# A change to a kernel

A Trainium2 kernel in raw Bass. Each change is traced through the code before it is run; then its result is given, and at the end why.

## The inputs

The reference program's inputs, by name, type and shape:

~~~text
x: float32 [64, 64, 128]
ctx_1024: float32 [64, 64, 128]
g_xattn: float32 [2]
g_ffn: float32 [2]
L0_xattn_Wq: float32 [128, 128]
L0_xattn_Wk: float32 [128, 128]
L0_xattn_Wv: float32 [128, 128]
L0_xattn_Wo: float32 [128, 128]
L0_ffn_ln1_w: float32 [2, 128]
L0_ffn_ln1_b: float32 [2, 128]
L0_ffn_ln2_w: float32 [2, 128]
L0_ffn_ln2_b: float32 [2, 128]
L0_ffn_wq: float32 [2, 128, 128]
L0_ffn_wk: float32 [2, 128, 128]
L0_ffn_wv: float32 [2, 128, 128]
L0_ffn_wo: float32 [2, 128, 128]
L0_ffn_bq: float32 [2, 128]
L0_ffn_bk: float32 [2, 128]
L0_ffn_bv: float32 [2, 128]
L0_ffn_bo: float32 [2, 128]
L0_ffn_gate_w: float32 [2, 128, 8]
L0_ffn_gate_b: float32 [2, 8]
L0_ffn_e_w1: float32 [2, 8, 128, 512]
L0_ffn_e_b1: float32 [2, 8, 512]
L0_ffn_e_w2: float32 [2, 8, 512, 128]
L0_ffn_e_b2: float32 [2, 8, 128]
L1_xattn_Wi_w: float32 [8, 384]
L1_xattn_Wi_b: float32 [8]
L1_xattn_Wf_w: float32 [8, 384]
L1_xattn_Wf_b: float32 [8]
L1_xattn_gn_w: float32 [128]
L1_xattn_gn_b: float32 [128]
L1_ffn_weight_int8: int8 [128, 128]
L1_ffn_weight_scale: float32 [128, 1]
L1_ffn_bias: float32 [128]
~~~

## The kernel

This version passes the check below. Parts that the changes do not touch are left out, as marked.

~~~python
from contextlib import ExitStack
import concourse.bass as bass
from concourse import mybir
P = 128
NSEQ, SEQ, D = 64, 64, 128
TOK = NSEQ * SEQ
NT = TOK // P
SPT = P // SEQ
HEADS, HD = 16, 8
MH, MHD = 8, 16
NE, DFF = 8, 512
CH = DFF // P
BLK = 512
NB = TOK // BLK
# ... lines 15 to 21 stand in the diff
CHT = NT // NCH
QW = QT * P
TURN = P
NTURN = (2 * TOK + (TURN - 1) * NE) // TURN
# ... lines 26 to 37 left out
GROUP = 8
NGROUP = NT // GROUP
LEAD = GROUP + 7
# ... lines 41 to 50 left out
def seen(eng, sem, value):
    if isinstance(value, int) and value <= 0:
        return
    eng.wait_ge(sem, value)
def capped(value, most):
    return min(value, most) if isinstance(value, int) else value
# ... lines 57 to 77 left out
def straight(steps, hooks=(), n=NT):
    hooks = dict(hooks)
    for i in range(n + max(step[0] for step in steps)):
        if i in hooks:
            hooks[i]()
        for step in steps:
            t = i - step[0]
            if 0 <= t < n:
                step[1](t, t % 2, *(t % buffers for buffers in step[2:]))
def later(steps, lag):
    return [(step[0] + lag,) + tuple(step[1:]) for step in steps if step]
def chained(eng, segments, hooks=(), n=NT, unroll=4):
# ... lines 90 to 93 left out
    def at(i):
# ... lines 95 to 112 left out
    for seg in range(len(segments)):
        stop = seg * n + head + (SEAM if seg else 0)
        while i < stop:
            at(i)
# ... lines 117 to 120 left out
    while i < n * len(segments) + max(lags):
        at(i)
        i += 1
def build(nc, A, out):
    with ExitStack() as ctx:
        def sb(name, shape, dt=F32):
            return ctx.enter_context(nc.sbuf_tensor(name, shape, dt))
# ... lines 128 to 151 left out
        rowb = sb("rowb", [P, 5 * D + 20])
        tg = sb("tg", [P, 4])
        coef = sb("coef", [P, 4])
# ... lines 155 to 164 stand in the diff
        block_ones = sb("block_ones", [P, P])
        block_tri = sb("block_tri", [P, P])
        delta = sb("delta", [P, MH, SEQ])
# ... lines 168 to 172 left out
        before = sb("before", [NSEQ, NSEQ])
# ... lines 174 to 188 left out
        xcts = sb("xcts", [P, 2, 2, P])
        xts, cts = xcts[:, :, 0, :], xcts[:, :, 1, :]
        ctx_in = sb("ctx_in", [P, 2, D])
# ... lines 192 to 199 stand in the diff
        rowmax = sb("rowmax", [P, 2, HEADS])
        work = sb("work", [P, 2 * CH * BLK])
        wraw = work[:, 2048:2560].rearrange("p (k d) -> p k d", k=4)
        hx = work[:, 0:2 * BLK].rearrange("p (b n) -> p b n", b=2)
        onehot_b = work[:, :].rearrange("p (b j n) -> p b j n", b=4, n=P)
        tw1s = work[:, 0:2 * DFF].rearrange("p (b n) -> p b n", b=2)
# ... lines 206 to 212 stand in the diff
        shifted = work[:, 0:2048].rearrange("p (b n) -> p b n", b=2)
        probs = work[:, 2048:4096].rearrange("p (b n) -> p b n", b=2)
        w1s = work[:, 0:2 * DFF].rearrange("p (b n) -> p b n", b=2)
# ... lines 216 to 220 left out
        recip = sb("recip", [P, 2, HEADS])
# ... lines 222 to 285 left out
        ps_s = psum("ps_s", 1024)
# ... lines 287 to 289 left out
        ps_a = psum("ps_a", 512)
        ps_v = psum("ps_v", 512)
        x_d = nc.dram_tensor("x_rows", (TOK, D), F32, kind="Internal").ap()
        y_d = nc.dram_tensor("y_rows", (YROWS, D), F32, kind="Internal").ap()
        ps_s3 = ps_s[:, :].rearrange("p (r n) -> p r n", r=2)
        names = """weights_loaded b2b_loaded ffn_w_loaded pool_const setup_t setup_copied dve_setup
        bn_done stat_link vare_ready std_ready rstd_ready xn_ready xt_ready xts_ready ctx_used
        scores_begun proj_ready k_ready qk_ready kbd_ready vbd_ready scores_ready max_ready shifted_ready probs_ready
        pt_ready pts_ready yt_ready yts_ready o_ready recip_ready y_ready outp_ready x_updated bias_added
        pre_tr pre_sb logits_ps logits_sb route_link route_exp mask_ready rank_ps slot_link onehots_ready inv_used rows_known xa_stored turn_tr turn_x turn_w1 turn_w2 turn_hid turn_gelu turn_out turn_y first_added xg0_loaded xg1_loaded xg2_loaded xg3_loaded y0_stored y1_stored y2_stored y3_stored hmean_ready seqlog_ready
        place_ps place_link tables_ready w1s_ready w2s_ready hs_ready quad_hid quad_gelu quad_out quad_added
        rows_ps rows_added
        xg_tr cg_tr xg_sb cg_sb gates_ps gates_sb gate_link gexp_ready gln_ready
        csum_ps avec_ready adiag_ready a_ready d_ready ctil_ready qcopy_ready col_ready sum_ready cent_ready sqsum_ready gained negmd_ready emd_ready
        vb16_ready gn_link square_ready gve_ready gstd_ready nbias_ready late_loaded x0_loaded x1_loaded x2_loaded x3_loaded inner_ready stats_done first_done second_done biased fin_link qb_ready amax_ready amrow_ps
        amrow_done scale_ps scale_ready q8_ready q8t_ps q8t_ready acc8_ready o1_ready o3_ready xb_ready
        ctx0_loaded ctx1_loaded dup0_loaded dup1_loaded out0_stored out1_stored """
        S = {n: sem(n) for n in names.split()}
# ... lines 308 to 320 left out
        ATT = {"x": 0, 0: NT, 1: 2 * NT, "m": 3 * NT}
        TB = {"x": 0, 0: NT, 1: 2 * NT}
        UPD = {"x": 0, 0: NT, 1: 2 * NT, "m": 3 * NT}
        NCHUNK = 4
        CHUNK = NT // NCHUNK
        x_v = A["x"].rearrange("(t s) i d -> (s i) t d", s=SPT)
        ctx_v = A["ctx_1024"].rearrange("(t s) i d -> t (s i) d", s=SPT)
        ctxd_v = A["ctx_1024"].rearrange("(t s) i d -> t i s d", s=SPT)
        out_v = out.rearrange("(u v s) i d -> u (s i) v d", v=QT, s=SPT)
# ... lines 330 to 352 left out
        for name, at in row_loads:
# ... lines 354 to 361 left out
        for name, at in (("g_xattn", R_G), ("g_ffn", R_G + 2)):
# ... lines 363 to 380 left out
        def _(sp):
# ... lines 382 to 385 left out
            def late_loads():
                for dst, src in small_loads:
                    sp.dma_start(dst, src).then_inc(S["late_loaded"], 16)
                sp.dma_start(b2b[:, :, :], A["L0_ffn_e_b2"][0:1, :, :].to_broadcast([P, NE, D])
                             ).then_inc(S["b2b_loaded"], 16)
            def ctx_load(base):
                def fn(t, par):
                    if isinstance(t, int) and t == 2:
                        late_loads()
                    seen(sp, S["ctx_used"], base + t - 1)
                    sp.dma_start(ctx_in[:, par, :], ctx_v[bass.ds(t, 1), :, :].rearrange("a p d -> p (a d)")
                                 ).then_inc(ctx_loaded[par], 16)
# ... lines 398 to 437 left out
        def _(pool):
            n = [0]
            def fresh(ins):
                n[0] += 1
                ins.then_inc(S["pool_const"], 1)
                pool.wait_ge(S["pool_const"], n[0])
            def select(ap, pattern, base, mult, cmp=ALU.is_ge, fill=0.0):
                fresh(pool.affine_select(out=ap, in_=ap, compare_op=cmp, fill=fill, base=base,
                                         pattern=pattern, channel_multiplier=mult))
            fresh(pool.memset(ident[:, :], 0.0))
            select(ident[:, :], [[-1, P]], 0, 1, ALU.not_equal, 1.0)
            fresh(pool.memset(ones_row[:, :], 1.0))
            CONSTS.append(n[0])
            def head_mask(buf, hh, hd, width, rows_):
                for part_no in range(P // rows_):
                    part = buf[part_no * rows_:(part_no + 1) * rows_, :, :]
                    fresh(pool.memset(part, 1.0))
                    select(part, [[-hd, hh], [0, width]], 0, 1)
                    select(part, [[hd, hh], [0, width]], hd - 1, -1)
            fresh(pool.memset(vst[:, :, :, :, :, :], 0.0))
            for half in range(2):
# ... lines 459 to 468 stand in the diff
                    select(part, [[0, 8], [-1, SEQ]], 0, 1, ALU.is_ge, NEG)
                fresh(pool.memset(ones_b[:, :], 1.0))
                fresh(pool.memset(lower[:, :], 1.0))
                select(lower[:, :], [[1, P]], -1, -1)
                fresh(pool.iota(col_no[:, :], pattern=[[1, P]], base=0, channel_multiplier=0,
                                allow_small_or_imprecise_dtypes=True))
                fresh(pool.iota(turn_col[:, :], pattern=[[1, NTURN]], base=0, channel_multiplier=0,
                                allow_small_or_imprecise_dtypes=True))
                fresh(pool.iota(row_no[:, :], pattern=[[P, NT]], base=0, channel_multiplier=1,
                                allow_small_or_imprecise_dtypes=True))
                fresh(pool.iota(turn_no[:, :, :], pattern=[[1, NTURN], [0, NE]], base=0, channel_multiplier=0,
                                allow_small_or_imprecise_dtypes=True))
                fresh(pool.memset(sum_a[:, :, :], 0.0))
                fresh(pool.memset(sum_b[:, :, :], 0.0))
                fresh(pool.iota(iota8[:, :, :], pattern=[[0, NT], [1, NE]], base=0, channel_multiplier=0,
                                allow_small_or_imprecise_dtypes=True))
                fresh(pool.memset(upto_a[:, :], 0.0))
                fresh(pool.memset(upto_b[:, :], 0.0))
                CONSTS.append(n[0])
            def other_constants():
                fresh(pool.memset(magic[:, :], -MAGIC))
                head_mask(kmask4, 4, MHD, SEQ, 4 * MHD)
                fresh(pool.memset(vmask16[:, :, :], 0.0))
                v = vmask16[:, :, :].rearrange("p (n g) d -> p n g d", g=2)
                for half in range(2):
                    fresh(pool.memset(v[half * 64:(half + 1) * 64, :, half, :], 1.0))
                fresh(pool.memset(vbd16[:, :, :, :, :], 1.0))
                for half in range(2):
                    for par in range(2):
                        v = vbd16[half * 64:(half + 1) * 64, par, :, :, MHD:MHD + 1].rearrange(
                            "p s (n g) o -> p s n g o", g=2)[:, :, :, 1 - half, :]
                        fresh(pool.memset(v, 0.0))
                fresh(pool.memset(block_ones[:, :], 0.0))
                fresh(pool.memset(block_tri[:, :], 0.0))
                fresh(pool.memset(delta[:, :, :], 0.0))
                for half in range(2):
                    a, b = half * 64, (half + 1) * 64
                    fresh(pool.memset(block_ones[a:b, a:b], 1.0))
                    fresh(pool.memset(block_tri[a:b, a:b], 1.0))
                    select(block_tri[a:b, a:b], [[1, 64]], 0, -1)
                    select(delta[a:b, :, :], [[0, MH], [-1, SEQ]], 0, 1, ALU.not_equal, 1.0)
                fresh(pool.memset(before[:, :], 1.0))
                select(before[:, :], [[1, NSEQ]], -1, -1)
                fresh(pool.memset(ones_seq[:, :], 1.0))
                fresh(pool.iota(place_no[:, :], pattern=[[1, PLACES]], base=0, channel_multiplier=0,
                                allow_small_or_imprecise_dtypes=True))
                fresh(pool.iota(pair_no[:, :, :], pattern=[[1, NQUAD], [0, NE]], base=0, channel_multiplier=0,
                                allow_small_or_imprecise_dtypes=True))
                fresh(pool.iota(dump_col[:, :], pattern=[[0, NQUAD], [SEQ, QUAD]], base=TOK, channel_multiplier=0,
                                allow_small_or_imprecise_dtypes=True))
                fresh(pool.iota(col_off[:, :], pattern=[[0, NQUAD], [-SEQ, QUAD]], base=-TOK, channel_multiplier=SEQ,
                                allow_small_or_imprecise_dtypes=True))
                fresh(pool.memset(inner_all[:, TOK:TOK + QN], 0.0))
                fresh(pool.memset(h_all[:, TOK:TOK + QN], 0.0))
                CONSTS.append(n[0])
# ... lines 524 to 534 stand in the diff
                    if l == 0:
                        pool.wait_ge(S["inner_ready"], t + 1)
                    else:
                        pool.wait_ge(S["xn_ready"], SELF1 + t + 1)
                    pool.tensor_tensor(tile(inner, t), tile(inner, t), obias[:, l, :], ALU.add
                                       ).then_inc(S["bias_added"], 1)
                return fn
# ... lines 542 to 546 left out
            def fetch(t, par):
                seen(pool, S["second_done"], t - RING + 1)
                for c, dst in enumerate((y_first, y_second)):
                    pool.indirect_dma_start(tile(dst, t), None, y_d, bass.IndirectOffsetOnAxis(slot_of[:, c, t:t + 1], 0)
                                            ).then_inc(fetched[t % RING], 16)
            routing_constants()
            chained(pool, [[(2, kbd_step(ATT["x"])), None], [(2, kbd_step(ATT[0])), (4, bias_step(0))]])
# ... lines 554 to 561 left out
            straight(later([(2, kbd_step(ATT[1])), (3, bias_step(1))], LEAD) + [(0, fetch)])
            def second_weights(t, par):
                seen(pool, S["quad_out"], t - 1)
                e = pool.value_load(expert_of[0:1, bass.ds(t, 1)], min_val=0, max_val=NE - 1)
                pool.tensor_copy(w2s[:, par, :].unsqueeze(1), w2[:, bass.ds(e, 1), :, :].rearrange("p e c d -> p e (c d)")
# ... lines 567 to 577 left out
            def query_copy(t, par):
                seen(pool, S["scores_ready"], ATT["m"] + t - 1)
                pool.tensor_copy(qts[:, par, :], h_t[:, bass.ds(t * P, P)]).then_inc(S["qcopy_ready"], 1)
            def vbd16_step(t, par):
                pool.wait_ge(dup_loaded[par], arrived(t, par, 32))
                seen(pool, S["o_ready"], ATT["m"] + t - 1)
# ... lines 584 to 586 left out
            def adiag_step(t, par):
                seen(pool, S["a_ready"], t - 1)
                pool.tensor_tensor(adiag[:, par, :, :],
                                   avec[:, bass.ds(t, 1), :].rearrange("p a h -> p (a h)").unsqueeze(2).to_broadcast([P, MH, SEQ]),
# ... lines 591 to 612 left out
        def _(act):
            for dst, src in first_loads:
                act.dma_start(dst, src).then_inc(S["weights_loaded"], 16)
            k = [0]
            def copied(dst, src):
                k[0] += 1
                act.wait_ge(S["setup_t"], k[0])
                nc.scalar.copy(dst, src).then_inc(S["setup_copied"], 1)
# ... lines 621 to 624 left out
            def take_over(t):
# ... lines 626 to 630 left out
                for dst, src in moves.get(t, ()):
                    nc.scalar.copy(dst, src).then_inc(S["setup_copied"], 1)
            def evac_t(base, l, vk, both):
                def fn(t, par):
                    act.wait_ge(S["xt_ready"], TB[base] + t + 1)
                    if vk is None:
                        if isinstance(t, int):
                            take_over(t)
                        i = nc.scalar.copy(xcts[:, par, :, :].rearrange("p a k -> p (a k)"), ps_x[:, 0:2 * P])
                    else:
                        i = nc.scalar.activation(xts[:, par, :], ps_x[:, 0:P], ACT.Identity,
                                                 bias=vec(vk + 1, l), scale=vec(vk, l))
                    i.then_inc(S["xts_ready"], 1)
                return fn
            def evac_qkv(base, l):
                def fn(t, par, slot):
                    act.wait_ge(S["proj_ready"], ATT[base] + t + 1)
                    seen(act, S["scores_ready"], ATT[base] + t - 1)
                    dst = kts[:, par, :, :].rearrange("p s k -> p (s k)")
                    if l is None:
                        nc.scalar.copy(dst, ps_a[:, P:2 * P]).then_inc(S["k_ready"], 1)
                    else:
                        nc.scalar.activation(dst, ps_a[:, P:2 * P], ACT.Identity, bias=vec(5, l)
                                             ).then_inc(S["k_ready"], 1)
                    if l is None:
                        nc.scalar.copy(qts[:, par, :], ps_a[:, 0:P]).then_inc(S["qk_ready"], 1)
                    else:
                        nc.scalar.activation(qts[:, par, :], ps_a[:, 0:P], ACT.Identity, bias=vec(4, l)
                                             ).then_inc(S["qk_ready"], 1)
                    for g in range(2):
                        h_ = slice(64 * g, 64 * g + 64)
                        i = nc.scalar.copy(vst[h_, slot, :, :, g, 0:HD],
                                           ps_a[h_, 2 * P:3 * P].rearrange("p (s j d) -> p s j d", s=SPT, d=HD))
                    i.then_inc(S["vbd_ready"], 1)
                return fn
            def exp_step(base):
                def fn(t, par):
                    act.wait_ge(S["shifted_ready"], ATT[base] + t + 1)
                    nc.scalar.activation(probs[:, par, :], shifted[:, par, :], ACT.Exp, scale=HD ** -0.5
                                         ).then_inc(S["probs_ready"], 1)
                return fn
            def evac_pt(base):
                def fn(t, par):
                    act.wait_ge(S["pt_ready"], ATT[base] + t + 1)
                    nc.scalar.copy(probs_t[:, par, :], ps_t[:, :]).then_inc(S["pts_ready"], 1)
                return fn
            def evac_yt(base):
                def fn(t, par):
                    act.wait_ge(S["yt_ready"], ATT[base] + t + 1)
                    nc.scalar.copy(yts[:, par, :], ps_v[:, P:2 * P]).then_inc(S["yts_ready"], 1)
                return fn
            def inner_step(t, par):
                nc.scalar.activation(tile(inner, t), tile(x_res, t), ACT.Identity, bias=nbias[:, bass.ds(t, 1)],
                                     scale=rstd[:, bass.ds(t, 1)]).then_inc(S["inner_ready"], 1)
# ... lines 685 to 688 left out
            def pre_affine(g):
                act.wait_ge(S["pre_tr"], g + 1)
                seen(act, S["logits_ps"], g - 1)
                nc.scalar.activation(hx[:, g % 2, :], (ps_x, ps_a)[g % 2][:, :], ACT.Identity, bias=vec(3, 0),
                                     scale=vec(2, 0)).then_inc(S["pre_sb"], 1)
            def seq_affine(g):
                act.wait_ge(S["pre_tr"], NB + g + 1)
                nc.scalar.activation(h_t[:, g * BLK:(g + 1) * BLK], (ps_x, ps_a)[g % 2][:, :], ACT.Identity,
                                     bias=vec(3, 1), scale=vec(2, 1)).then_inc(S["pre_sb"], 1)
            def turn_affine(t, par):
                act.wait_ge(S["turn_tr"], t + 1)
                nc.scalar.activation(txs[:, par, :], (ps_x, ps_a)[par][:, 0:TURN], ACT.Identity, bias=vec(3, 0),
                                     scale=vec(2, 0)).then_inc(S["turn_x"], 1)
# ... lines 702 to 723 left out
            def normalise(t, par):
# ... lines 725 to 727 left out
                nc.scalar.activation(xn[:, par, :], tile(inner, t), ACT.Identity, bias=nbias[:, t:t + 1],
                                     scale=rstd[:, t:t + 1]).then_inc(S["xn_ready"], 1)
# ... lines 730 to 764 left out
            def keys(t, par):
# ... lines 766 to 769 left out
                i.then_inc(S["kbd_ready"], 1)
            def decay_exp(t, par):
                act.wait_ge(S["shifted_ready"], ATT["m"] + t + 1)
                seen(act, S["ctil_ready"], t - 1)
                nc.scalar.activation(probs[:, par, 0:512], shifted[:, par, 0:512], ACT.Exp).then_inc(S["d_ready"], 1)
            def evac_ctil(t, par):
                act.wait_ge(S["pt_ready"], ATT["m"] + t + 1)
                nc.scalar.copy(probs_t[:, par, 0:512], (ps_a, ps_x)[par][:, :]).then_inc(S["pts_ready"], 1)
            def copy_col(t, par):
                act.wait_ge(S["o_ready"], ATT["m"] + t + 1)
                o = (ps_o, ps_v)[par][:, 0:MH * (MHD + 1)].rearrange("p (h d) -> p h d", h=MH)
                nc.scalar.copy(norm_col[:, bass.ds(t, 1), :].rearrange("p a h -> p (a h)").unsqueeze(2), o[:, :, MHD:MHD + 1]
# ... lines 782 to 789 left out
            nc.scalar.activation(csum[:, :, :], csum[:, :, :], ACT.Exp, scale=-1.0).then_inc(S["emd_ready"], 1)
            act.wait_ge(S["gve_ready"], 1)
            nc.scalar.activation(gtmp[:, :, :], lsig[:, :, :], ACT.Sqrt, scale=1.0 / MHD).then_inc(S["gstd_ready"], 1)
            row_std(CH_NORM1)
            act.wait_ge(S["nbias_ready"], 2 + NGROUP + 1)
            for t in range(NT):
                nc.scalar.activation(tile(inner, t), tile(x_res, t), ACT.Identity, bias=nbias[:, t:t + 1],
                                     scale=rstd[:, t:t + 1]).then_inc(S["xn_ready"], 1)
# ... lines 798 to 810 left out
        def _(pe):
            pe.wait_ge(S["pool_const"], CONSTS[0])
            pe.wait_ge(S["weights_loaded"], 16 * len(first_loads))
            def mm(o, a, b, start=True, stop=True):
                return nc.tensor.matmul(o, a, b, start=start, stop=stop, skip_group_check=True)
# ... lines 816 to 818 left out
            mm(ps_v[:, 0:20], ones_row[:, :], rows[:, 512:532]).then_inc(S["setup_t"], 1)
            pe.wait_ge(S["setup_copied"], 2)
            def setup_piece(t):
                seat = ps_x[:, 2 * P:4 * P]
                if t == 3:
                    pe.wait_ge(S["dve_setup"], 2)
                    nc.tensor.transpose(seat[:, 0:78], vecs[:, :], ident[0:78, 0:78])
                    mm(seat[:, 80:96], wg_raw[:, 0, :], ident[0:16, 0:16])
                    mm(seat[:, 96:112], wg_raw[:, 1, :], ident[0:16, 0:16], True, False)
                    mm(seat[:, 96:112], wg_raw[:, 2, :], ident[0:16, 0:16], False, True)
                    nc.tensor.transpose(seat[:, P:2 * P], w8f[:, :], ident[:, :])
                elif t in (4, 5):
                    mm(seat, ones_row[:, :], rows[:, (t - 4) * 256:(t - 3) * 256])
                elif t == 6:
                    for l in range(LAYERS):
                        mm(seat[:, l * D:(l + 1) * D], vec(6, l).to_broadcast([P, P]), wself[:, l, 3, :], True, False)
                        mm(seat[:, l * D:(l + 1) * D], ones_row[:, :], rows[:, R_BO + l * D:R_BO + (l + 1) * D],
# ... lines 836 to 841 stand in the diff
            def transposes(base, nbase):
                def fn(t, par):
# ... lines 844 to 849 stand in the diff
                w = (lambda k: wx[:, k, :]) if l is None else (lambda k: wself[:, l, k, :])
                def fn(t, par):
                    pe.wait_ge(S["xts_ready"], TB[base] + t + 1)
                    src = xts[:, par, :] if l is not None else cts[:, par, :]
                    mm(ps_a[:, P:2 * P], w(1), src)
                    mm(ps_a[:, 0:P], w(0), xts[:, par, :])
                    wv = w(2).rearrange("p (j g d) -> p g j d", g=2, d=HD)
                    for s in range(SPT):
                        for g in range(2):
                            at = 2 * P + s * SEQ
                            i = mm(ps_a[64 * g:64 * g + 64, at:at + SEQ].rearrange("p (j d) -> p j d", d=HD),
# ... lines 861 to 882 stand in the diff
                    pe.wait_ge(S["probs_ready"], ATT[base] + t + 1)
                    for j in range(HEADS // 2):
                        i = nc.tensor.transpose(ps_t[:, j * P:(j + 1) * P], probs[:, par, j * P:(j + 1) * P], ident[:, :])
                    i.then_inc(S["pt_ready"], 1)
                return fn
            def weigh(base):
                def fn(t, par, slot):
                    pe.wait_ge(S["pts_ready"], ATT[base] + t + 1)
                    for j in range(HEADS // 2):
                        for s in range(SPT):
                            i = mm(ps_o[64 * s:64 * s + 64, j * 2 * (HD + 1):(j + 1) * 2 * (HD + 1)],
                                   probs_t[:, par, j * P + s * SEQ:j * P + (s + 1) * SEQ],
                                   vst[:, slot, s, j, :, :].rearrange("p g d -> p (g d)"))
                    i.then_inc(S["o_ready"], 1)
                return fn
            def transpose_y(base):
                def fn(t, par):
                    pe.wait_ge(S["y_ready"], ATT[base] + t + 1)
                    nc.tensor.transpose(ps_v[:, P:2 * P], y[:, par, :], ident[:, :]).then_inc(S["yt_ready"], 1)
                return fn
            def out_project(base, l):
                def fn(t, par):
                    pe.wait_ge(S["yts_ready"], ATT[base] + t + 1)
                    mm(ps_v[:, 0:D], yts[:, par, :], wx[:, 3, :] if l is None else wself[:, l, 3, :]
                       ).then_inc(S["outp_ready"], 1)
# ... lines 908 to 916 stand in the diff
                for q in range(SUB):
                    i = nc.tensor.transpose((ps_x, ps_a)[g % 2][:, q * P:(q + 1) * P], tile(h_t, g * SUB + q), ident[:, :])
                i.then_inc(S["pre_tr"], 1)
# ... lines 920 to 926 left out
            def pre_logits(g):
                pe.wait_ge(S["pre_sb"], g + 1)
                for q in range(SUB):
                    t = g * SUB + q
                    i = mm(ps_o[:, t * NE:(t + 1) * NE], hx[:, g % 2, q * P:(q + 1) * P], gatew[:, 0, :])
                i.then_inc(S["logits_ps"], 1)
            def ranks():
                pe.wait_ge(S["mask_ready"], 1)
                m = chosen_b[:, :, :].rearrange("p t e -> p (t e)")
                mm(ps_a[:, 0:NT * NE], lower[:, :], m)
                mm(ps_x[:, 0:NT * NE], ones_b[:, :], m).then_inc(S["rank_ps"], 1)
            def invert(k):
                pe.wait_ge(S["onehots_ready"], k + 1)
                for j in range(COLS):
                    i = mm(ps_v[:, 0:NTURN], onehot_b[:, k % 4, j, :], onehot_a[:, k % 2, j, :],
# ... lines 942 to 946 left out
            def turn_hidden(t, par):
                pe.wait_ge(S["turn_x"], t + 1)
                pe.wait_ge(S["turn_w1"], t + 1)
                for c in range(CH):
                    i = mm((ps_s, ps_t)[par][:, c * TURN:(c + 1) * TURN], tw1s[:, par, c * P:(c + 1) * P], txs[:, par, :])
                i.then_inc(S["turn_hid"], 1)
            def turn_second(t, par, slot_):
                pe.wait_ge(S["turn_gelu"], t + 1)
                if isinstance(t, int):
                    pe.wait_ge(S["turn_w2"], t + 1)
                    seen(pe, S["turn_y"], t - 1)
                for c in range(CH):
                    i = mm((ps_o, ps_v)[par][:, 0:D], gels[:, par, c * TURN:(c + 1) * TURN],
# ... lines 960 to 975 left out
            mm(ps_a[0:NSEQ, 0:NE], hmean[:, :], gatew[:, 1, :]).then_inc(S["seqlog_ready"], 1)
            pe.wait_ge(S["route_link"], ROUTE_AT(1, ROUTE_COUNTS))
            mm(ps_a[0:NSEQ, 0:NE], before[:, :], counts[:, :])
            mm(ps_a[:, NE:2 * NE], ones_seq[:, :], counts[:, :]).then_inc(S["place_ps"], 1)
# ... lines 980 to 983 left out
            mm(ps_x[:, 2 * PLACES:2 * PLACES + NSEQ], b2w[:, :], cw_t[:, :]).then_inc(S["place_ps"], 1)
# ... lines 985 to 1059 left out
            def scores16(t, par):
                pe.wait_ge(S["qcopy_ready"], t + 1)
                pe.wait_ge(S["kbd_ready"], ATT["m"] + t + 1)
                seen(pe, S["ctil_ready"], t)
                pe.sem_inc(S["scores_begun"], 1)
                for s in range(SPT):
                    for r in range(2):
                        h_ = slice(64 * r, 64 * r + 64)
                        i = mm(ps_s3[64 * s:64 * s + 64, r, 0:4 * SEQ], qts[h_, par, s * SEQ:(s + 1) * SEQ],
                               km16[h_, par, s, :, :].rearrange("p h k -> p (h k)"))
                i.then_inc(S["scores_ready"], 1)
# ... lines 1071 to 1077 left out
            def weigh16(t, par):
                pe.wait_ge(S["pts_ready"], ATT["m"] + t + 1)
# ... lines 1080 to 1092 left out
            mm(ps_v[:, 0:1], ones_row[:, :], am1[:, 0:1]).then_inc(S["scale_ps"], 1)
# ... lines 1094 to 1108 left out
        def _(dve):
            V = nc.vector
            def sums_step(src, need=None, base=0, done="bn_done"):
                def sums(t, par):
                    if need:
                        dve.wait_ge(S[need], base + t + 1)
                    V.bn_stats(stats[:, bass.ds(t, 1), :].rearrange("p a s -> p (a s)"), tile(src, t)
                               ).then_inc(S[done], 1)
                return sums
            def row_means(k, need, a=0, b=NT, twice=False, done="bn_done"):
# ... lines 1119 to 1123 left out
                c = slice(a, b)
# ... lines 1125 to 1136 left out
            def row_rstd(k, a=0, b=NT, twice=False, bias=False):
                n_, c = (2 if twice else 1), slice(a, b)
# ... lines 1139 to 1147 left out
            def norm_step(src, base, tb, scale):
                def fn(t, par):
                    if isinstance(t, int):
                        seen(dve, S["xt_ready"], TB[tb] + t - 1)
                    V.tensor_scalar(xn[:, par, :], tile(src, t), mean[:, bass.ds(t, 1)], scale[:, bass.ds(t, 1)],
                                    ALU.subtract, ALU.mult).then_inc(S["xn_ready"], 1)
                return fn
            def shift_step(base):
                def fn(t, par):
                    dve.wait_ge(S["scores_ready"], ATT[base] + t + 1)
                    s3 = ps_s[:, :].rearrange("p (h k) -> p h k", k=SEQ)
                    V.tensor_reduce(rowmax[:, par, :], s3, AXX, ALU.max).then_inc(S["max_ready"], 1)
                    dve.wait_ge(S["max_ready"], ATT[base] + t + 1)
                    V.tensor_tensor(shifted[:, par, :].rearrange("p (h k) -> p h k", k=SEQ), s3,
                                    rowmax[:, par, :].unsqueeze(2).to_broadcast([P, HEADS, SEQ]), ALU.subtract
                                    ).then_inc(S["shifted_ready"], 1)
                return fn
            def y_step(base):
                def fn(t, par):
                    dve.wait_ge(S["o_ready"], ATT[base] + t + 1)
                    o3_ = ps_o[:, 0:HEADS * (HD + 1)].rearrange("p (h d) -> p h d", h=HEADS)
                    V.reciprocal(recip[:, par, :].unsqueeze(2), o3_[:, :, HD:HD + 1]).then_inc(S["recip_ready"], 1)
                    dve.wait_ge(S["recip_ready"], ATT[base] + t + 1)
                    V.tensor_tensor(y[:, par, :].rearrange("p (h d) -> p h d", h=HEADS), o3_[:, :, 0:HD],
                                    recip[:, par, :].unsqueeze(2).to_broadcast([P, HEADS, HD]), ALU.mult
                                    ).then_inc(S["y_ready"], 1)
                return fn
            def add_step(base, dst, scale):
                def fn(t, par):
                    dve.wait_ge(S["outp_ready"], ATT[base] + t + 1)
                    if base != "x":
                        dve.wait_ge(S["bias_added"], base * NT + t + 1)
                    V.scalar_tensor_tensor(tile(dst, t), ps_v[:, 0:D], scale, tile(dst, t), ALU.mult, ALU.add
# ... lines 1181 to 1189 stand in the diff
                    k[0] += 1
                    i.then_inc(S["route_link"], 1)
                    dve.wait_ge(S["route_link"], k[0])
                r = slice(0, rows_)
                lg, c1, c2 = logits[r, 0:n, :], cw[r, 0:n, :], oneh[r, 0:n, :]
                def wide(v):
                    return v[r, 0:n].unsqueeze(2).to_broadcast([rows_, n, NE])
# ... lines 1197 to 1208 left out
                if l == 1:
                    link(V.tensor_copy(chosen[:, 0:1, :], c1))
                    link(V.tensor_copy(chosen[:, 1:2, :], c2))
                    link(V.tensor_tensor(counts[:, :].unsqueeze(1), c1, c2, ALU.add))
# ... lines 1213 to 1237 left out
            def top_step():
                dve.wait_ge(S["logits_ps"], NB)
                V.tensor_tensor(logits[:, :, :], ps_o[:, 0:NT * NE].rearrange("p (t e) -> p t e", e=NE),
                                rowb[:, R_GB0:R_GB0 + NE].unsqueeze(1).to_broadcast([P, NT, NE]), ALU.add
# ... lines 1242 to 1289 left out
            def turn_weights(t, par, slot_):
# ... lines 1291 to 1295 left out
                V.tensor_copy(tb2s[:, slot_, :].unsqueeze(1), b2b[:, bass.ds(e, 1), :])
                V.tensor_copy(tw1s[:, par, :].unsqueeze(1), w1[:, bass.ds(e, 1), :]).then_inc(S["turn_w1"], 1)
                V.tensor_copy(tw2s[:, slot_, :].unsqueeze(1), w2[:, bass.ds(e, 1), :, :].rearrange("p e c d -> p e (c d)")
# ... lines 1299 to 1312 left out
            for q in range(4):
                dve.wait_ge(x_loaded[q], 16)
                for t in range(q * (NT // 4), (q + 1) * (NT // 4)):
                    sums_step(x_res)(t, 0)
# ... lines 1317 to 1330 left out
            dve.wait_ge(S["x_updated"], UPD[0] + NT)
# ... lines 1332 to 1348 left out
            hooks = {}
            for g in range(NGROUP):
                a, b = GROUP * g, GROUP * (g + 1)
# ... lines 1352 to 1358 stand in the diff
            row_stats(CH_PRE1, 4 * NT)
            for g in range(NB + 2):
                if g < NB:
# ... lines 1362 to 1369 left out
            def make_tables():
# ... lines 1371 to 1381 left out
                for src, dst, d in ((upto_a, upto_b, 1), (upto_b, upto_a, 2), (upto_a, upto_b, 4)):
                    link(V.tensor_tensor(dst[:, NE:2 * NE], src[:, NE:2 * NE], src[:, NE - d:2 * NE - d], ALU.add))
                link(V.scalar_tensor_tensor(place_base[:, :], upto_b[0:NSEQ, NE - 1:2 * NE - 1], float(QUAD),
                                            ps_a[0:NSEQ, 0:NE], ALU.mult, ALU.add))
                link(V.tensor_tensor(chosen_place[:, :, :], chosen[:, :, :],
                                     place_base[:, :].unsqueeze(1).to_broadcast([NSEQ, 2, NE]), ALU.mult))
# ... lines 1388 to 1394 left out
                link(V.tensor_tensor(past[:, :, :], pair_no[:, :, :],
                                     upto_b[0:1, NE:2 * NE].unsqueeze(1).to_broadcast([1, NQUAD, NE]), ALU.is_ge))
# ... lines 1397 to 1404 left out
                link(V.tensor_copy(inner[:, :].rearrange("p (q i) -> p q i", i=SEQ),
                                   ps_x[:, 2 * PLACES:2 * PLACES + NSEQ].unsqueeze(2).to_broadcast([P, NSEQ, SEQ])))
# ... lines 1407 to 1457 left out
            def decay_shift(t, par):
                dve.wait_ge(S["a_ready"], t + 1)
                a3 = ps_t[:, par * 512:(par + 1) * 512].rearrange("p (h k) -> p h k", k=SEQ)
                V.tensor_reduce(maxes[:, bass.ds(t, 1), :].rearrange("p a h -> p (a h)"), a3, AXX, ALU.max
                                ).then_inc(S["max_ready"], 1)
                dve.wait_ge(S["max_ready"], ATT["m"] + t + 1)
                seen(dve, S["d_ready"], t - 1)
                V.tensor_tensor(shifted[:, par, 0:512].rearrange("p (h k) -> p h k", k=SEQ), a3,
                                maxes[:, bass.ds(t, 1), :].rearrange("p a h -> p (a h)").unsqueeze(2).to_broadcast([P, MH, SEQ]),
                                ALU.subtract).then_inc(S["shifted_ready"], 1)
            def ctil_step(t, par):
                dve.wait_ge(S["d_ready"], t + 1)
                dve.wait_ge(S["scores_ready"], ATT["m"] + t + 1)
# ... lines 1471 to 1488 left out
            def head_norms():
# ... lines 1490 to 1496 left out
                dve.wait_ge(S["shifted_ready"], ATT["m"] + NT)
# ... lines 1498 to 1514 left out
                for q in range(NCHUNK):
# ... lines 1516 to 1518 left out
                    V.tensor_tensor(x_res[:, q * w:(q + 1) * w], x_res[:, q * w:(q + 1) * w], h_t[:, q * w:(q + 1) * w], ALU.add
                                    ).then_inc(S["x_updated"], 1)
            head_norms()
            dve.wait_ge(S["x_updated"], UPD["m"] + NCHUNK)
# ... lines 1523 to 1526 left out
            for q in range(NCH):
                dve.wait_ge(S["xn_ready"], NORM1 + (q + 1) * CHT)
                part = inner[:, q * CHT * D:(q + 1) * CHT * D]
                V.tensor_reduce(ends[:, 0, q:q + 1], part, AXX, ALU.min).then_inc(S["fin_link"], 1)
                V.tensor_reduce(ends[:, 1, q:q + 1], part, AXX, ALU.max).then_inc(S["fin_link"], 1)
# ... lines 1532 to 1581 left out
~~~

## The check

Each version is built for the chip and then run in the instruction-level simulator with its race detector on. The run must end, and the outputs must be finite and agree with the reference within bounds. A version can fail by a data race, a semaphore race, a deadlock, NaN or inf, wrong values, a read of memory that it has not written, or a refusal by the build. The simulator fills memory that was never written with NaN and refuses most reads of bytes that still belong to an earlier tile.

## Change 1, to the kernel above

~~~diff
--- before.py
+++ after.py
@@ -15,7 +15,8 @@
 SUB = BLK // P
 LAYERS = 2
 L_SCORES, L_WEIGH, L_OUT = 4, 5, 6
-KM_HEADS = 8
+GROUPS = 4
+HPG = HEADS // GROUPS
 VBUFS = 4
 QT = 2
 NCH = 4
@@ -155,10 +156,12 @@
         b2b = sb("b2b", [P, NE, D])
         ident = sb("ident", [P, P])
         identb = sb("identb", [P, P], BF16)
+        ident_seqs = sb("ident_seqs", [P, SPT, SEQ], BF16)
+        zeros_b = sb("zeros_b", [P, P], BF16)
         ones_row = sb("ones_row", [1, P])
         lower = sb("lower", [P, P], BF16)
         ones_b = sb("ones_b", [P, P], BF16)
-        kmask = sb("kmask", [P, 8, SEQ])
+        kmask = sb("kmask", [P, HPG, SEQ])
         kmask4 = sb("kmask4", [P, 4, SEQ])
         vmask16 = sb("vmask16", [P, SPT * MH, MHD])
         causal = sb("causal", [P, 8, SEQ], BF16)
@@ -192,8 +195,8 @@
         ctx_dup = sb("ctx_dup", [P, 2, SPT, D])
         qts = sb("qts", [P, 2, P])
         kts = sb("kts", [P, 2, SPT, SEQ])
-        kbd = sb("kbd", [P, 2, 8, P])
-        km = kbd[:, :, :, :].rearrange("p b a n -> p b (a n)").rearrange("p b (s h k) -> p b s h k", s=SPT, h=8)
+        kbd = sb("kbd", [P, 2, HPG, P])
+        km = kbd[:, :, :, :].rearrange("p b a n -> p b (a n)").rearrange("p b (s h k) -> p b s h k", s=SPT, h=HPG)
         vst = sb("vst", [P, VBUFS, SPT, HEADS // 2, 2, HD + 1])
         obias = sb("obias", [P, LAYERS, D])
         vbd16 = sb("vbd16", [P, 2, SPT, MH, MHD + 1])
@@ -206,7 +209,7 @@
         tw2s = work[:, 2 * DFF:6 * DFF].rearrange("p (b n) -> p b n", b=4)
         xw = work[:, 0:2 * BLK].rearrange("p (b n) -> p b n", b=2)
         ctx4 = work[:, 2 * BLK:4 * BLK].rearrange("p (b a d) -> p b a d", b=2, a=SUB)
-        km16 = kbd[:, :, 0:4, :].rearrange("p b a n -> p b (a n)").rearrange("p b (s h k) -> p b s h k", s=SPT, h=4)
+        km16 = kbd[:, :, :, :].rearrange("p b a n -> p b (a n)").rearrange("p b (s h k) -> p b s h k", s=SPT, h=4)
         txs = work[:, 6 * DFF:6 * DFF + 2 * TURN].rearrange("p (b n) -> p b n", b=2)
         ty = work[:, 7 * DFF:7 * DFF + XBUFS * D].rearrange("p (b n) -> p b n", b=XBUFS)
         y_first, y_second = h_all[:, 0:TOK], w12[:, 0:TOK]
@@ -459,10 +462,15 @@
                 for slot in range(VBUFS):
                     fresh(pool.memset(vst[half * 64:(half + 1) * 64, slot, :, :, half, HD:HD + 1], 1.0))
             CONSTS.append(n[0])
-            head_mask(kmask, KM_HEADS, HD, SEQ, KM_HEADS * HD)
+            head_mask(kmask, HPG, HD, SEQ, HPG * HD)
             def routing_constants():
                 fresh(pool.memset(identb[:, :], 0.0))
                 select(identb[:, :], [[-1, P]], 0, 1, ALU.not_equal, 1.0)
+                fresh(pool.memset(zeros_b[:, :], 0.0))
+                fresh(pool.memset(ident_seqs[:, :, :], 0.0))
+                for half in range(2):
+                    part = ident_seqs[half * 64:(half + 1) * 64, :, :]
+                    select(part, [[0, SPT], [-1, SEQ]], 0, 1, ALU.not_equal, 1.0)
                 fresh(pool.memset(causal[:, :, :], 0.0))
                 for half in range(2):
                     part = causal[half * 64:(half + 1) * 64, :, :]
@@ -524,11 +532,10 @@
             def kbd_step(base):
                 def fn(t, par):
                     pool.wait_ge(S["qk_ready"], base + t + 1)
-                    for g in range(SPT):
-                        i = pool.tensor_tensor(km[:, par, g, :, :],
-                                               kts[:, par, g:g + 1, :].to_broadcast([P, 8, SEQ]),
-                                               kmask[:, :, :], ALU.mult)
-                    i.then_inc(S["kbd_ready"], 1)
+                    pool.tensor_tensor(km[:, par, :, :, :],
+                                       kts[:, par, :, :].unsqueeze(2).to_broadcast([P, SPT, HPG, SEQ]),
+                                       kmask[:, :, :].unsqueeze(1).to_broadcast([P, SPT, HPG, SEQ]), ALU.mult
+                                       ).then_inc(S["kbd_ready"], 1)
                 return fn
             def bias_step(l):
                 def fn(t, par):
@@ -836,6 +843,7 @@
                            False, True)
             def ctx_transpose(base):
                 def fn(t, par):
+                    seen(pe, S["xts_ready"], TB[base] + t)
                     pe.wait_ge(ctx_loaded[par], arrived(t, par, 16))
                     nc.tensor.transpose(ps_x[:, P:2 * P], ctx_in[:, par, :], ident[:, :]).then_inc(S["ctx_used"], 1)
                 return fn
@@ -844,6 +852,8 @@
                     if base == "x" and isinstance(t, int):
                         setup_piece(t)
                     pe.wait_ge(S["xn_ready"], nbase + t + 1)
+                    if base != "x":
+                        pe.wait_ge(S["xts_ready"], TB[base] + t)
                     nc.tensor.transpose(ps_x[:, 0:P], xn[:, par, :], ident[:, :]).then_inc(S["xt_ready"], 1)
                 return fn
             def project(base, l):
@@ -861,22 +871,30 @@
                                    src[:, s * SEQ:(s + 1) * SEQ], wv[:, g, :, :])
                     i.then_inc(S["proj_ready"], 1)
                 return fn
+            def score_products(t, par, turned, masked):
+                for u in range(GROUPS):
+                    q, r, at = (u + turned) % SPT, u // 2, u % 2 * HPG * SEQ
+                    h_ = slice(32 * u, 32 * u + 32)
+                    i = mm(ps_s3[64 * q:64 * q + 64, r, at:at + HPG * SEQ], qts[h_, par, q * SEQ:(q + 1) * SEQ],
+                           km[h_, par, q, :, :].rearrange("p h k -> p (h k)"), not masked, True)
+                return i
             def scores(base, masked):
                 def fn(t, par):
                     pe.wait_ge(S["kbd_ready"], ATT[base] + t + 1)
                     seen(pe, S["shifted_ready"], ATT[base] + t)
                     pe.sem_inc(S["scores_begun"], 1)
-                    for s in range(SPT if masked else 0):
-                        for r in range(2):
-                            h_ = slice(64 * r, 64 * r + 64)
-                            mm(ps_s3[64 * s:64 * s + 64, r, :], identb[h_, h_],
-                               causal[h_, :, :].rearrange("p a b -> p (a b)"), True, False)
-                    for s in range(SPT):
-                        for r in range(2):
-                            h_ = slice(64 * r, 64 * r + 64)
-                            i = mm(ps_s3[64 * s:64 * s + 64, r, :], qts[h_, par, s * SEQ:(s + 1) * SEQ],
-                                   km[h_, par, s, :, :].rearrange("p h k -> p (h k)"), not masked, True)
-                    i.then_inc(S["scores_ready"], 1)
+                    for r in range(2 if masked else 0):
+                        h_ = slice(64 * r, 64 * r + 64)
+                        mm(ps_s3[:, r, :], ident_seqs[h_, :, :].rearrange("p s q -> p (s q)"),
+                           causal[h_, :, :].rearrange("p a b -> p (a b)"), True, False)
+                    score_products(t, par, 0, masked)
+                return fn
+            def other_scores(base, masked):
+                def fn(t, par):
+                    if isinstance(t, int) and t + L_SCORES - 1 >= NT and base != "x":
+                        mm(ps_s3[:, 0, 0:1], zeros_b[:, :], zeros_b[:, 0:1], False, False)
+                    pe.sem_inc(S["scores_begun"], 1)
+                    score_products(t, par, 1, masked).then_inc(S["scores_ready"], 1)
                 return fn
             def transpose_probs(base):
                 def fn(t, par):
@@ -908,9 +926,10 @@
                 return fn
             def attention(base, l, nbase):
                 return [(L_SCORES, scores(base, l is not None)),
+                        (1, ctx_transpose(base)) if l is None else None, (1, transposes(base, nbase)),
+                        (L_SCORES, other_scores(base, l is not None)),
                         (L_OUT, transpose_y(base)), (L_WEIGH, transpose_probs(base)),
-                        (2, project(base, l)), (1, ctx_transpose(base)) if l is None else None,
-                        (1, transposes(base, nbase)), (L_OUT, out_project(base, l)), (L_WEIGH, weigh(base), VBUFS)]
+                        (2, project(base, l)), (L_OUT, out_project(base, l)), (L_WEIGH, weigh(base), VBUFS)]
             def pre_transpose(g):
                 pe.wait_ge(S["xn_ready"], PRE0 + (g + 1) * SUB)
                 seen(pe, S["pre_sb"], g - 1)
@@ -1181,9 +1200,9 @@
                                            ).then_inc(S["x_updated"], 1)
                 return fn
             def attention(base, src, dst, nbase, norm, scale):
-                return [(L_OUT, y_step(base)), (1, norm_step(src, nbase, base, norm)),
-                        (L_SCORES, shift_step(base)), (L_OUT + 1, sums_step(dst, "x_updated", UPD[base])),
-                        (L_OUT, add_step(base, dst, scale))]
+                return [(L_OUT, y_step(base)), (L_SCORES, shift_step(base)),
+                        (L_OUT + 1, sums_step(dst, "x_updated", UPD[base])), (L_OUT, add_step(base, dst, scale)),
+                        (0, norm_step(src, nbase, base, norm))]
             def best_two(rows_, n, l):
                 k = [ROUTE_AT(l, 0)]
                 def link(i):
@@ -1352,7 +1371,7 @@
                 hooks[a + LEAD - 1] = lambda k=CH_SELF1 + g, a=a, b=b: row_means(k, b, a, b, False, "stats_done")
                 hooks[a + LEAD] = lambda k=CH_SELF1 + g, a=a, b=b: row_rstd(k, a, b, False, True)
             attend = attention(1, inner, inner, SELF1, rstd, 1.0)
-            straight(later([attend[0]] + attend[2:], LEAD)
+            straight(later(attend[:-1], LEAD)
                      + [(4, combine_first), (5, combine_second), (6, sums_step(inner, "second_done", 0, "stats_done"))], hooks)
             dve.wait_ge(S["x_updated"], UPD[1] + NT)
             dve.wait_ge(S["pool_const"], CONSTS[3])
~~~

### Trace

1. Hunks in order.
 - Constants: `KM_HEADS` becomes `GROUPS = 4`, `HPG = 16 // 4 = 4`.
 - SBUF: adds `ident_seqs` and `zeros_b` (bf16); `kmask` halves.
 - SBUF: `kbd` halves; `km` is viewed with h=4.
 - `km16` takes all of `kbd`.
 - Pool: `head_mask` over 32-row parts, plus constants in `routing_constants`.
 - Pool: `kbd_step` is one `tensor_tensor`.
 - PE: `ctx_transpose` gains an `xts_ready` wait, and so does `transposes` for self layers.
 - PE: scores become `scores` plus `other_scores` on `ps_s`.
 - PE list: both transposes move between the two score halves.
 - DVE list: `norm_step` goes from lag 1, second, to lag 0, last.
 - DVE self 1: `attend[:-1]`.

2. Shapes. `kbd` per parity is 4*128 = 512 floats, and (s=2, h=4, k=64) is 512. `km16` has the same 512. SBUF shrinks by 4096 + 1024 bytes and grows by 512, so space is no issue. Is any reader of `kbd` or `kmask` left with eight heads? `kbd_step` and `score_products` use HPG; `km16` uses 4; no printed line uses the old width.

3. Mask. `head_mask(kmask, 4, 8, 64, 32)` fills parts 0, 32, 64, 96. In each part, head hh is 1 on rows 8hh to 8hh+7. Product u uses rows 32u to 32u+31, heads 4u to 4u+3. Output is r=u//2, column (u%2)*256. Heads 0-3 fall at bank 0 column 0, 4-7 at 256, 8-11 at bank 1 column 0, 12-15 at 256. `shift_step` reads "p (h k)" in that order, so the values agree.

4. Pool operand. Output and both inputs are [P, 2, 4, 64] with zero steps at the broadcasts: three free dims, all in SBUF, and none in PSUM. The skill's DVE page names three 3-D patterns for the two-tensor form, which this fits. One instruction now carries `kbd_ready`, so its completion covers both sequences.

5. New constants. Does PE read `ident_seqs`, `causal` or `zeros_b` before Pool writes them? `routing_constants()` runs before `chained(pool, ...)`, each `fresh` waits for its own increment, and `scores` waits `kbd_ready`. The first `kbd_ready` comes after all of them. `CONSTS` records n[0] itself, so the extra steps shift no threshold.

6. Causal mask. `ident_seqs[h_]` is [64, 128], one at q = k mod 64; the product puts row q of `causal` on partitions q and 64+q, 512 columns, one bank. r=0 uses rows 0-63 into bank 0, r=1 rows 64-127 into bank 1. `start=True` clears and then sets the bits on all partitions; the score products with start False add to it.

7. PSUM collisions. First pass: u=0 goes to partitions 0-63 of bank 0, u=1 to 64-127 of bank 0, u=2 and u=3 likewise in bank 1. Two row tiles share a bank but never a quadrant. The Trainium skill's PSUM page quotes a guide that bars different row tiles from one bank, yet its measured collision is by bank × quadrant, and for two different engines different quadrants ran clean. Second pass swaps q: u=1 now writes bank 0 partitions 0-63, where u=0 wrote. Can u=1 overlap that earlier u=0? A full 128-row transpose sits between (step `(1, transposes)`), and it needs every row group; matmuls end in program order.

8. Drain of the pipeline. At iteration i = t+4 the transpose index is t+3. For t = 29, 30, 31 none is issued, and `t + L_SCORES - 1 >= NT` (32) issues the zero matmul over 128 rows into bank 0 column 0. The bits there are set by the mask, so 0 is added. For base x the next segment's transposes 0, 1, 2 stand in if positions are paired across segments, as the `None` placeholders suggest; the body of `at` is left out.

9. Unmasked start flags. In x, u=1 of the second pass has start True on bank 0 partitions 0-63 and clears bits, not the data of u=0 in columns 0-255. Nothing accumulates later in the group, so the values stay.

10. `ps_x` reuse. Formerly `project(i-2)` waited `xts_ready` ≥ TB+i-1 ahead of the transposes. Now `transposes(t)` with t=i-1 waits TB+t, the same number, and for x `ctx_transpose` waits it, one step earlier on the same queue. Setup pieces in `ps_x[:, 256:512]` follow that wait too; `take_over` precedes the evacuating copy. The write after read stays ordered.

11. Buffers `xts`, `qts`, `kbd`. `evac_t(t+2)` waits a transpose in PE iteration t+3, after `project(t)` in t+2. `evac_qkv(t)` waits `scores_ready` t-1, now raised only by `other_scores(t-2)`, so both halves have read `qts` and `km`. One increment per tile remains, so the ATT offsets hold.

12. `xn` with lag 0. `norm_step(t)` in iteration t overwrites the buffer read by transpose t-2, of PE iteration t-1. Trip 2 waits `xt_ready` ≥ 1. In a dynamic trip that wait is absent, but `shift_step(i-4)` ahead of it waits `other_scores(i-4)` in PE iteration i, after transpose i-1.

13. Deadlock. PE at i=10 needs norm 9, at the end of DVE iteration 9. That iteration needs scores 5 and out-projection 3, both PE iteration 9. No cycle. Left at lag 1 behind shift it would have closed one. For layer 1 `normalise` runs on ACT, and the ACT lists are left out; a lag of 1 placed behind `exp_step` would be a cycle, but no printed line shows that. The old wait by `project` is consistent with evacuation one iteration earlier.

14. Row statistics for segment 0 at i=32 rather than 33: tile 0 of `x_res` is updated by i=6. The hooks that compute its mean are left out. `attend[:-1]` drops exactly the norm step.

15. `scores_begun` is now incremented twice a tile. Printed lines only increment it, scores16 included; no wait on it is printed.

16. Weighing. No printed line produces a fault. The riskiest access is the second half's write of a bank quadrant used by another row tile, closed by the intervening full-array transpose or `mm(ps_s3[:, 0, 0:1], zeros_b...)`. The remaining doubt is the unseen ACT order and hooks, a deadlock first if anything. The forecast is a pass.

Verdict before the run: it passes the check (chance of passing: 73 in 100).

### Result

The version failed with a data race.

~~~text
PsumBankConflict: PSUM bank conflict (core 0): PE WRITE(ps_s) and the earlier PE WRITE(ps_s) both use PSUM bank 0, partitions 64-95, and nothing orders them: the earlier instruction is PE instruction #25 and engine PE is only synchronized with PE instructions through #23. PSUM collision: two Tensor Engine matmuls from different row tiles (stationary operands at SBUF partitions 32 and 0, tiling mode 32x64) write the same PSUM bank quadrant (partitions 64-127 and 64-127) without ordering. The PE array runs different row tiles of one tiling mode concurrently; on trn2 this is NRT error 1004 (PSUM_COLLISION) at 4 or more fp32 columns per matmul and silently wrong sums at 1-2 columns.
Prior Instruction I-4040 :  PE Matmult out=[dt.float32@ps_s_set+65792:[[1024, 64], [1, 256]]] in=[dt.float32@kbd_set+33024:[[1024, 32], [1, 256]], dt.float32@qts_set+8256:[[256, 32], [1, 64]]] start_tensor_calc=True stop_tensor_calc=True tile_size=(32, 64) tile_position=(32, 64) 
Current Instruction I-4055 :  PE Matmult out=[dt.float32@ps_s_set+65536:[[1024, 64], [1, 256]]] in=[dt.float32@kbd_set+256:[[1024, 32], [1, 256]], dt.float32@qts_set+64:[[256, 32], [1, 64]]] start_tensor_calc=True stop_tensor_calc=True tile_size=(32, 64) tile_position=(0, 64) 
~~~

## Trying a fix

I-4040 is `u = 1` of the first pass: stationary rows from partition 32, output 65792 = 64*1024 + 256, so partitions 64-127, column 256. I-4055 is `u = 0` of the second pass: rows from partition 0, output 65536, the same partitions at column 0 of bank 0. `start` is True, so the base is "x". `(u + turned) % SPT` hands each quadrant to another row tile. The change relies on the transposes between the halves as a fence, but the check credits PE only through #23, before instruction #25. The first half increments nothing at completion; `scores_begun` is raised ahead of its products. A repair needs a completion count from the last first-half product, waited for before the second half. That covers both banks, every base and the drain.

~~~diff
--- before.py
+++ after.py
@@ -307,5 +307,5 @@
         vb16_ready gn_link square_ready gve_ready gstd_ready nbias_ready late_loaded x0_loaded x1_loaded x2_loaded x3_loaded inner_ready stats_done first_done second_done biased fin_link qb_ready amax_ready amrow_ps
         amrow_done scale_ps scale_ready q8_ready q8t_ps q8t_ready acc8_ready o1_ready o3_ready xb_ready
-        ctx0_loaded ctx1_loaded dup0_loaded dup1_loaded out0_stored out1_stored """
+        ctx0_loaded ctx1_loaded dup0_loaded dup1_loaded out0_stored out1_stored half_ready """
         S = {n: sem(n) for n in names.split()}
         ctx_loaded = [S["ctx0_loaded"], S["ctx1_loaded"]]
@@ -888,8 +888,9 @@
                         mm(ps_s3[:, r, :], ident_seqs[h_, :, :].rearrange("p s q -> p (s q)"),
                            causal[h_, :, :].rearrange("p a b -> p (a b)"), True, False)
-                    score_products(t, par, 0, masked)
+                    score_products(t, par, 0, masked).then_inc(S["half_ready"], 1)
                 return fn
             def other_scores(base, masked):
                 def fn(t, par):
+                    pe.wait_ge(S["half_ready"], ATT[base] + t + 1)
                     if isinstance(t, int) and t + L_SCORES - 1 >= NT and base != "x":
                         mm(ps_s3[:, 0, 0:1], zeros_b[:, :], zeros_b[:, 0:1], False, False)
~~~

Matmuls complete in order, so the `u = 3` increment covers all four first-half products, and the second half starts only after it. One increment per tile fits `ATT[base] + t + 1` in all three bases. PE waits only on its own earlier work, so no new cycle arises. One more semaphore should fit. Masked layers, where 64-row mask products precede 32-row products, and the left-out ACT order were not reached before; they hold most of the doubt. Chance of passing: 73 in 100.

The patched version passed the check.

The run confirms the semaphore as a repair for the check; the patched version was not run on a chip. It cures the fault: the second half waits for the completed first half. That gives up any overlap between them. The zero matmul in `other_scores` and `zeros_b` stay, no longer needed as a fence; no run tested them alone. The forecast's doubt over the ACT order rested on left-out lines, and the check passed.

## Why change 1 failed

The deciding rule, from the message and from the Trainium skill's PSUM page, is that writes from different row tiles of one tiling mode into one bank and quadrant need ordering, which software has to supply. Before the change, row halves `r=0` and `r=1` wrote different banks, so the score products of a tile never brought two row tiles to one quadrant of a bank.

Such an overlap on a chip gives error 1004 at 256 columns. Whether the intervening full-array transpose already prevents it there, the runs do not settle.

The trace in hindsight. Step 7 found the mirror of the reported pair (u=0 in the first half, then u=1 in the second, on partitions 0-63 of the same bank) and closed it wrongly, by taking an intervening full-array transpose for a fence. The check did not accept that, and the PSUM page leaves the ordering of row tiles to software. Step 10 listed the transposes' waits, yet none was tested against the first half's products.

Step 8 accepted the zero matmul as the same sort of fence in the drain, also without a rule; the patched version keeps it, but places the semaphore wait ahead of it. Step 16 repeated the closure. Step 4 applied the Vector page's three 3-D patterns to a Pool instruction, though that page describes Vector instructions; the operand passed in the patched version. Step 13's ACT doubt did not materialize there.

To carry over. When matmuls from different row tiles of one tiling mode write the same PSUM bank and quadrant, require a semaphore wait, direct or through another engine, or an explicit drain, that puts the later matmul after the earlier one's completion; neither queue order nor an intervening full-array transpose satisfies the check.
